# Two-block graph attention network with residual sums and layer normalisation

A Trainium2 kernel in raw Bass, and a series of changes to it. Each change is traced through the code, then its result is given.

The kernel counts edges with one-hot products, stores a mask of absent edges in `mask_dram`, and then runs seven attention phases `j` from 0 to 6 over ten tiles of 125 nodes, two tiles per trip. Phases 0 and 2 to 5 transpose and project the tiles in an "H" part and then aggregate them in a "G" part, while phases 1 and 6 have no "H" part: they aggregate, add a residual and normalise each row. TensorE forms transposes and products in PSUM, ScalarE copies the high parts and takes exponentials, VectorE forms the low parts, softmax terms and sums, and the GpSimd queue moves tiles between DRAM and the two-slot `nat` and `ring` buffers. All ordering is by hand, through counting semaphores such as `s_tr`, `s_nat`, `s_fin` and `s_xst`, so each engine's program order has to agree with the others' waits.

## The inputs

The reference program's inputs, by name, type and shape:

~~~text
x: float32 [1250, 768]
src: int32 [20000]
dst: int32 [20000]
L0_gnn_W1: float32 [768, 768]
L0_gnn_att_src1: float32 [768]
L0_gnn_att_dst1: float32 [768]
L0_gnn_b1: float32 [768]
L0_gnn_W2: float32 [768, 768]
L0_gnn_att_src2: float32 [768]
L0_gnn_att_dst2: float32 [768]
L0_gnn_b2: float32 [768]
L1_gnn_W1: float32 [768, 2048]
L1_gnn_a1_src: float32 [4, 512]
L1_gnn_a1_dst: float32 [4, 512]
L1_gnn_b1: float32 [2048]
L1_gnn_W2: float32 [2048, 768]
L1_gnn_a2_src: float32 [1, 768]
L1_gnn_a2_dst: float32 [1, 768]
L1_gnn_b2: float32 [768]
~~~

## The kernel

This version passes the check below. Parts that the changes do not touch are left out, as marked.

~~~python
import concourse.bass as bass
from concourse import mybir
from contextlib import ExitStack
N, E, D, HEADS, HID = 1250, 20000, 768, 4, 512
T = 125
NT = N // T
PAIRS = NT // 2
KD = D // 128
KH = HID // 128
HALF = D // 2
CP = 2 * T
CH = 4
EC = CH * T
NS = E // EC
NEG = -3.0e38
SLOPE = 0.2
EPS = 1e-5
AC = 2 * HEADS
HW0, HW1 = D + 2, HID + 2
NATT = 3 + HEADS
LAST = NATT - 1
def gnn(nc, x, src, dst, W1a, s1a, d1a, b1a, W2a, s2a, d2a, b2a, W1b, s1b, d1b, b1b, W2b, s2b, d2b, b2b, out):
    f32, f32r, bf16, f16 = mybir.dt.float32, mybir.dt.float32r, mybir.dt.bfloat16, mybir.dt.float16
    i32, u16 = mybir.dt.int32, mybir.dt.uint16
    ALU, ACT, AX = mybir.AluOpType, mybir.ActivationFunctionType, mybir.AxisListType
    ctx = ExitStack()
    with ctx:
        def sb(name, shape, dt):
            return ctx.enter_context(nc.sbuf_tensor(name, shape, dt))
        def sem(name):
            return ctx.enter_context(nc.semaphore(name))
        def pair(name):
            return [sem(name + "0"), sem(name + "1")]
        mask_dram = nc.dram_tensor("mask_dram", (N, N), bf16).ap()
        h2_dram = nc.dram_tensor("h2_dram", (N, D), f32).ap()
        x1_dram = nc.dram_tensor("x1_dram", (N, D), f32).ap()
        CT = sb("CT", [128, NT * N], u16)
# ... lines 38 to 43 left out
        P = sb("P", [128, NT, CP], f32)
# ... lines 45 to 58 left out
        started = sb("started", [128, 4], f32)
        wct = sb("wct", [128, 2], f32)
        M = sb("M", [128, NT], f32)
        asc = sb("asc", [128, 2, NT], f32)
        pc = sb("pc", [128, 4, 2], f32)
        col = sb("col", [128, 2, 6], f32)
        rstd = sb("rstd", [128, 2, 2], f32)
        expo = sb("expo", [128, 1], f32)
        tab = sb("tab", [1, 3 * NT], i32)
        h0_hi = hb[:, 0:NT * HW0].rearrange("p (s f) -> p s f", f=HW0)
        h0_lo = hb[:, NT * HW0:2 * NT * HW0].rearrange("p (s f) -> p s f", f=HW0)
        h1_hi = hb[:, 0:NT * HW1].rearrange("p (s f) -> p s f", f=HW1)
        h1_lo = hb[:, NT * HW1:2 * NT * HW1].rearrange("p (s f) -> p s f", f=HW1)
        TAIL = 2 * NT * HW1
        WA, WB, WC = KD * (D + 2), KD * (HID + AC), KH * (D + 2)
# ... lines 74 to 90 left out
        C = [arow[:, :], attv[:, :, :].rearrange("p n f -> p (n f)")[:, 0:N]]
# ... lines 92 to 95 left out
        ps_o = ctx.enter_context(nc.psum_tensor("ps_o", [128, 4, 512], f32))
        ps_h2 = ctx.enter_context(nc.psum_tensor("ps_h2", [128, 2, 512], f32))
        ps_t = ctx.enter_context(nc.psum_tensor("ps_t", [128, 512], f32))
        ps_a = ctx.enter_context(nc.psum_tensor("ps_a", [128, 512], f32))
# ... lines 100 to 119 left out
        FINAL = (1, LAST)
        def head(j): return j - 2 if 2 <= j < LAST else None
        def h_phase(j): return j not in FINAL
        def hw(j): return HID if head(j) is not None else D
        def ky(j): return KH if head(j) is not None else KD
        def tb(j): return 0 if j == 0 else 2 * NT + 2 * NT * head(j)
        def tg(j): return tb(j) + NT
        def ob(j): return {0: 0, 1: 2 * NT, LAST: 3 * NT + 2 * NT * HEADS}[j] if head(j) is None else 3 * NT + 2 * NT * head(j)
        def og(j): return ob(j) + (NT if h_phase(j) else 0)
        def ahead(j): return j > 2 and j != LAST
        def hh(j): return j * NT
        def h2b(j): return 0 if j == 0 else (1 + head(j)) * NT
        AS = {j: acol[0:T, min(j, 1) if j < 2 else (1 if j < LAST else 2), :, :] for j in range(NATT)}
# ... lines 133 to 160 left out
        EV = {e["key"]: e for e in events}
        def done(key): return EV[key]["first"] + EV[key]["n"]
        AT = {("H", 0): ("W1b_att1", "W2a_att", "W1b_att2"), ("G", 0): (None, "W1b_att3", "W1b_att0"), ("G", 1): (None, "W1b0", None)}
# ... lines 164 to 167 left out
        def weights_at(chunk, phase, j, i, u, points=(0, 1, 2), halves=False):
            at = AT.get((phase, j))
            if isinstance(at, str):
                if 1 in points and (u == 1 or halves) and not (isinstance(i, int) and i == PAIRS - 1):
                    chunk(at, i, None, *((u,) if halves else ()))
            elif at:
                if not isinstance(i, int):
                    if 1 in points:
                        chunk(at[1], i - 1, u)
                elif at[0 if i == 0 else 2]:
                    for c in [3 * u + point for point in points]:
                        chunk(at[0 if i == 0 else 2], c // 2, c % 2)
# ... lines 180 to 187 left out
        BIAS = [b1a, b2a] + [b1b] * HEADS + [b2b]
        ROUNDS = [(0, 4), (4, 4), (8, 2)]
        NROW = len(ROUNDS)
        def rl_final(j): return 0 if j == 1 else HEADS * PAIRS
        def rl_head(j): return head(j) * PAIRS
        BACK = [stage[0:T, 0, :], stage[0:T, 1, :], attv[0:T, 0, :], attv[0:T, 1, :], nat[0:T, 0, :], nat[0:T, 1, :]]
        def back(t): return ring[0:T, t % 2, :] if t >= NT - 2 else BACK[t % len(BACK)]
        def back_loads(j, t): return (0 if j == 1 else 1 + (t % len(BACK) < NT - 2 - len(BACK))) + t // len(BACK) + 1
        EARLY = 3
        def hst(j): return 0 if j == 0 else (1 + head(j)) * PAIRS
        def pairs(eng, body, after_first=None, before_last=None):
            body(0)
            if after_first:
                after_first()
            with eng.Fori(1, PAIRS - 1, 1) as i:
                body(i)
            if before_last:
                before_last()
            body(PAIRS - 1)
        def rows(i, u): return bass.ds(i * CP + u * T, T)
# ... lines 208 to 210 left out
        def _(sp):
            sp.dma_start(dst_i, dst.rearrange("(c e) -> c e", e=EC)).then_inc(s_edges, 16)
            sp.dma_start(src_i, src.rearrange("(c e) -> c e", e=EC)).then_inc(s_edges, 16)
            def chunk(key, h, q):
                ev = EV[key]
                w, c = ev["width"], number(ev, h, q)
                if ev["att"] and isinstance(h, int) and c == 0:
                    vectors(ev)
                g = ev["first"] + c
                if not isinstance(h, int) or not ev["ring"] or (ev["prev"] and not ev["prev"]["ring"]):
                    sp.wait_ge(s_wlo, g)
                elif g >= 2:
                    sp.wait_ge(s_wlo, g - 1)
                rows_ = bass.ds(128 * (ev["k0"] + c), 128)
                sp.dma_start(stage[:, q or 0, 0:w], ev["w"][rows_, ev["c0"]:ev["c0"] + w]).then_inc(s_wst[q or 0], 16)
# ... lines 226 to 295 left out
            for u in range(2):
                sp.wait_ge(s_hst[u], 16 * (1 + HEADS) * PAIRS)
                sp.wait_ge(s_xst[u], 16 * 2 * PAIRS)
        @block.gpsimd
        def _(pool):
            g = nc.gpsimd
            g.memset(ident[:, :], 0.0).then_inc(s_iota, 1)
            g.memset(edge[0:NT, 20:30], 1.0).then_inc(s_iota, 1)
            g.memset(ones[:, :], 1.0)
            g.memset(expo[:, :], -0.5)
            g.memset(zeros[:, :], 0.0)
            g.iota(iota[:, :], pattern=[[1, N]], base=0, channel_multiplier=0, allow_small_or_imprecise_dtypes=True)
            g.iota(selfcol[:, :], pattern=[[T, NT]], base=0, channel_multiplier=1, allow_small_or_imprecise_dtypes=True)
            g.iota(edge[:, 0:NT], pattern=[[T, NT]], base=0, channel_multiplier=0, allow_small_or_imprecise_dtypes=True)
            g.iota(edge[:, 10:11], pattern=[[1, 1]], base=-NS, channel_multiplier=1, allow_small_or_imprecise_dtypes=True)
            g.iota(edge[:, 11:12], pattern=[[1, 1]], base=1, channel_multiplier=1, allow_small_or_imprecise_dtypes=True)
            pool.wait_ge(s_iota, 2)
            g.affine_select(out=ident[:, :], in_=ident[:, :], compare_op=ALU.not_equal, fill=1.0, base=0,
                            pattern=[[-1, 128]], channel_multiplier=1)
            g.affine_select(out=edge[0:NT, 20:30], in_=edge[0:NT, 20:30], compare_op=ALU.is_gt, fill=0.0, base=0,
                            pattern=[[1, NT]], channel_multiplier=-1).then_inc(s_const, 1)
            def load_tile(srcd, j, i, u):
                t = tb(j) + 2 * i + u
                if not (j == 0 and isinstance(i, int) and i == 0):
                    if not (j == 2 and isinstance(i, int) and i == 0):
                        pool.wait_ge(s_tr, 2 * (t - 1))
                pool.dma_start(nat[0:T, u, :], srcd[rows(i, u), :]).then_inc(s_nat[u], 16)
            def h2_load(j, i, u):
                pool.wait_ge(s_hst[u], 16 * (hst(j) + i))
                pool.dma_start(ring[0:T, u, :], h2_dram[rows(i, u), :]).then_inc(s_rl[u], 16)
            def h2_store(j, i, u):
                pool.wait_ge(s_h2ev, h2b(j) + 2 * i + u + 1)
                pool.dma_start(h2_dram[rows(i, u), :], ring[0:T, u, :]).then_inc(s_hst[u], 16)
            for u in range(2):
                load_tile(x, 0, 0, u)
            for j in range(NATT):
                f = NT * (j == LAST)
                if h_phase(j):
                    pairs(pool, lambda i: [load_tile(x if j == 0 else x1_dram, j, i, u) for u in range(2)
                                           if not (isinstance(i, int) and i == 0)])
                    more = head(j) is not None and head(j) > 0
                    if more:
                        for u in range(2):
                            h2_load(j, 0, u)
                    def step(i):
                        for u in range(2):
# ... lines 342 to 347 left out
                else:
                    def res_load(i, u):
                        if isinstance(i, int) and i == 0:
                            pool.wait_ge(s_split, f + NT)
                            pool.wait_ge(s_hst[u], 16 * (hst(j - 1) + PAIRS))
                        pool.dma_start(ring[0:T, u, :], (x if j == 1 else x1_dram)[rows(i, u), :]).then_inc(s_rl[u], 16)
                    for u in range(2):
                        res_load(0, u)
                    def finish(i):
                        for u in range(2):
                            n = f + 2 * i + u
                            pool.wait_ge(s_var, n + 1)
                            g.tensor_tensor(rstd[0:T, u, 0:1], col[0:T, u, 5:6], expo[0:T, :], ALU.pow).then_inc(s_pow, 1)
                            pool.wait_ge(s_pow, 2 * n + 1)
                            g.tensor_tensor(rstd[0:T, u, 1:2], col[0:T, u, 3:4], rstd[0:T, u, 0:1], ALU.mult).then_inc(s_pow, 1)
                            last = isinstance(i, int) and i == PAIRS - 1
                            if not last:
                                res_load(i + 1, u)
                            elif j == 1 and u == 1:
                                next_block(0)
                            pool.wait_ge(s_fin, n + 1)
                            pool.dma_start((x1_dram if j == 1 else out)[rows(i, u), :], nat[0:T, u, :]).then_inc(s_xst[u], 16)
                    def next_block(u):
                        pool.wait_ge(s_xst[u], 16 * PAIRS)
                        load_tile(x1_dram, 2, 0, u)
                    pairs(pool, finish)
                    if j == 1:
                        next_block(1)
        @block.scalar
        def _(act):
            a = nc.scalar.activation
            def chunk(key, h, q):
                ev = EV[key]
                c = number(ev, h, q)
                if ev["hi"] is None:
                    return
                if isinstance(h, int) and c == 0:
                    free(key)
                act.wait_ge(s_wst[q or 0], 16 * (ev["slot_first"][q or 0] + h + 1))
                o = ev["hi"][:, c, 0:ev["width"]] if isinstance(h, int) else \
                    ev["hi"][:, bass.ds(c, 1), 0:ev["width"]].rearrange("p a f -> p (a f)")
                a(o, stage[:, q or 0, 0:ev["width"]], ACT.Copy).then_inc(s_whi, 1)
            def free(key):
                if w_free(key):
                    act.wait_ge(s_tuse, w_free(key))
                if key == "W2b0":
                    act.wait_ge(s_agg, 2 * NT)
            def free_before_loop(phase, j):
                at = AT.get((phase, j))
                if at and not isinstance(at, str) and at[1] and EV[at[1]]["hi"] is not None:
                    free(at[1])
            def transposed(t, u, K, func, rounds=(0, 1)):
                n = K // 2
                for r in rounds:
                    act.wait_ge(s_tr, 2 * t + r + 1)
                    if r == 0 and not (isinstance(t, int) and t < 2):
                        act.wait_ge(s_tuse, t - 1)
                    a(tr_hi[:, u, n * r:n * (r + 1), :], ps_t[:, 0:n * T].rearrange("p (k n) -> p k n", n=T), func)\
                        .then_inc(s_thi, 1)
            def h_tile(j, i, u):
                t = tb(j) + 2 * i + u
                w = hw(j)
                h = h0_hi if w == D else h1_hi
                act.wait_ge(s_tuse, t + 1)
                if w == D:
                    o = h[0:T, tile_of(i, u), 0:D].rearrange("p a (b f) -> p (a b) f", b=2)
                    a(o, ps_o[0:T, 2 * u:2 * u + 2, 0:HALF], ACT.Copy).then_inc(s_hhi, 1)
                else:
                    o = h[0:T, tile_of(i, u), 0:w].rearrange("p a (b f) -> p (a b) f", b=2)
                    a(o, ps_o[0:T, 2 * u:2 * u + 2, 0:w // 2], ACT.Copy).then_inc(s_hhi, 1)
            def row(j, k):
                rr = NROW * j + k
                t0, n = ROUNDS[k]
                act.wait_ge(s_row, rr + 1)
                a(arow[0:T, T * t0:T * (t0 + n)], ps_h2[0:T, rr % 2, 0:T * n], ACT.Copy).then_inc(s_rev, 1)
            def pair_row(j, i):
                act.wait_ge(s_prow, PAIRS * j + i + 1)
                if not (isinstance(i, int) and i == 0 and j == 0):
                    act.wait_ge(s_arg, NT * (PAIRS * j + i))
                a(prow[0:T, :, :], ps_a[0:T, 0:2 * CP].rearrange("p (a c) -> p a c", a=2), ACT.Copy).then_inc(s_prev, 1)
            def exps(j, i, half):
                for s in range(PAIRS * half, PAIRS * (half + 1)):
                    act.wait_ge(s_arg, NT * (PAIRS * j + i) + s + 1)
                    a(P[0:T, s, :], P[0:T, s, :], ACT.Exp, bias=asc[0:T, 1, s:s + 1]).then_inc(s_exp, 1)
            def p_high(j, i, u):
                p = NT * j + 2 * i + u
                act.wait_ge(s_p, NT * (PAIRS * j + i + 1))
                if not (isinstance(i, int) and i == 0 and j == 0):
                    act.wait_ge(s_agg, p - 1)
                a(p_hi[0:T, u, :, :], P[0:T, :, T * u:T * (u + 1)], ACT.Copy).then_inc(s_phi, 1)
            def split_high(j, tiles):
                for t in tiles:
                    if t == 0:
                        act.wait_ge(s_agg, NT * j)
                    if t < NT - 2:
                        act.wait_ge(s_back[t % len(BACK)], 16 * back_loads(j, t))
                    else:
                        act.wait_ge(s_h2ev, h2b(j - 1) + t + 1)
                    a(h0_hi[0:T, t, 0:D], back(t), ACT.Copy).then_inc(s_hhi, 1)
            def normalised(j, i, u):
                f = NT * (j == LAST) + 2 * i + u
                act.wait_ge(s_pow, 2 * f + 2)
                a(nat[0:T, u, :], nat[0:T, u, :], ACT.Identity, scale=rstd[0:T, u, 0:1], bias=rstd[0:T, u, 1:2]).then_inc(s_fin, 1)
            def evac(j, i, u):
                n = NT * j + 2 * i + u
                if j in FINAL:
                    f = NT * (j == LAST) + 2 * i + u
                    act.wait_ge(s_mean, f + 1)
                    a(junk[0:T, :], nat[0:T, u, :], ACT.Square, bias=col[0:T, u, 3:4], accum_out=col[0:T, u, 4:5])\
                        .then_inc(s_sq, 1)
                elif head(j) is not None:
                    act.wait_ge(s_oev, og(j) + 2 * i + u + 1)
                    a(junk[0:T, 0:HID], nat[0:T, u, 0:HID], ACT.Exp).then_inc(s_eexp, 1)
            def aggregate(j):
                if not ahead(j):
# ... lines 463 to 471 left out
                def body(i):
                    peeled = isinstance(i, int)
                    more = not (peeled and i == PAIRS - 1)
                    for u, before in ((0, (i - 1, 1)), (1, (i, 0))):
                        has = not (peeled and i == 0 and u == 0)
                        tt = tg(j) + 2 * before[0] + before[1] if j not in FINAL and has else None
                        if j in FINAL:
                            if not (peeled and i == 0):
                                normalised(j, i - 1, u)
                            if u == 0 and more:
                                pair_row(j, i + 1)
                            if has:
                                evac(j, *before)
                            if more:
                                exps(j, i + 1, u)
                            if u == 1 and more:
                                p_high(j, i + 1, 0)
                                p_high(j, i + 1, 1)
                            weights_at(chunk, "G", j, i, u)
                            continue
                        if has:
                            evac(j, *before)
                        if tt is not None:
                            transposed(tt, before[1], ky(j), func, (0,))
                        if u == 1 and more:
                            exps(j, i + 1, 1)
                        if u == 0 and more:
                            pair_row(j, i + 1)
                        if tt is not None:
                            transposed(tt, before[1], ky(j), func, (1,))
                        weights_at(chunk, "G", j, i, u)
                        if u == 0 and more:
                            exps(j, i + 1, 0)
                        if u == 1 and more:
                            p_high(j, i + 1, 0)
                            p_high(j, i + 1, 1)
                pairs(act, body, lambda: free_before_loop("G", j))
                if j in FINAL:
                    normalised(j, PAIRS - 1, 0)
                evac(j, PAIRS - 1, 1)
                if j in FINAL:
                    normalised(j, PAIRS - 1, 1)
                if j not in FINAL:
                    transposed(tg(j) + NT - 1, 1, ky(j), func)
            def counts_out(t):
                for r, (t0, n) in enumerate(ROUNDS):
                    rr = 3 * t + r
                    act.wait_ge(s_ctr, rr + 1)
                    a(CT3[0:T, t0:t0 + n, T * t:T * (t + 1)],
                      ps_ct[r][0:T, 0:n * T].rearrange("p (n c) -> p n c", c=T), ACT.Copy).then_inc(s_ctev, 1)
            for c in range(KD):
                chunk("W1a", c // 2, c % 2)
            for t in range(NT):
                if t >= 2:
                    act.wait_ge(s_mk, t - 1)
                act.wait_ge(s_cdone, t + 1)
                a(C[t % 2][0:T, :], ps_c[0:T, 0:N], ACT.Copy).then_inc(s_cev, 1)
                if t:
                    counts_out(t - 1)
            counts_out(NT - 1)
            for j in range(NATT):
                if h_phase(j):
                    for r in range(2):
                        transposed(tb(j), 0, KD, ACT.Copy, (r,))
                        if ahead(j):
                            row(j, r)
                    if ahead(j):
                        row(j, 2)
                    def body(i):
                        for u in range(2):
                            if not (isinstance(i, int) and i == PAIRS - 1 and u == 1):
                                transposed(tb(j) + 2 * i + u + 1, 1 - u, KD, ACT.Copy)
                            weights_at(chunk, "H", j, i, u)
                            if ahead(j) and isinstance(i, int) and i == PAIRS - 1:
                                if u == 0:
                                    pair_row(j, 0)
                                    exps(j, 0, 0)
                                    h_tile(j, i, u)
                                else:
                                    exps(j, 0, 1)
                                    h_tile(j, i, u)
                            else:
                                h_tile(j, i, u)
                                if not ahead(j) and isinstance(i, int) and i == PAIRS - 1 and u == 1:
                                    row(j, 0)
# ... lines 557 to 567 left out
        def _(dve):
# ... lines 569 to 609 left out
            def low(t, u, K, relu, rounds=(0, 1)):
                n = K // 2
                for r in rounds:
                    dve.wait_ge(s_thi, 2 * t + r + 1)
                    o = tr_lo[:, u, n * r:n * (r + 1), :]
                    p = ps_t[:, 0:n * T].rearrange("p (k n) -> p k n", n=T)
                    h = tr_hi[:, u, n * r:n * (r + 1), :].bitcast(f32)
                    if relu:
                        v.scalar_tensor_tensor(out=o, in0=p, scalar=0.0, in1=h, op0=ALU.max, op1=ALU.subtract)\
                            .then_inc(s_tlo, 1)
                    else:
                        v.tensor_tensor(o, p, h, ALU.subtract).then_inc(s_tlo, 1)
            def h_low(j, i, u):
# ... lines 623 to 628 left out
                else:
                    def v2(t): return t[0:T, tile_of(i, u), 0:w].rearrange("p a (b f) -> p (a b) f", b=2)
                    v.tensor_tensor(v2(h1_lo), ps_o[0:T, 2 * u:2 * u + 2, 0:w // 2], v2(h1_hi).bitcast(f32),
                                    ALU.subtract).then_inc(s_oev, 1)
            def a_cols(j, where, i, u):
                if where == "H":
# ... lines 635 to 642 left out
            def diag(j, k):
# ... lines 644 to 648 left out
                v.tensor_tensor(o, ident[0:T, 0:T].unsqueeze(1).broadcast_to([T, n, T]),
                                as_of(j)[:, t0:t0 + n].unsqueeze(2).broadcast_to([T, n, T]), ALU.mult).then_inc(s_diag, 1)
            def scaled(j):
                if j:
                    dve.wait_ge(s_arg, NT * PAIRS * j)
                    dve.wait_ge(s_exp, NT * PAIRS * j)
                v.tensor_scalar(asc[0:T, 0, :], as_of(j), 1.0 - SLOPE, None, ALU.mult)
                v.tensor_scalar(asc[0:T, 1, :], as_of(j), SLOPE, None, ALU.mult).then_inc(s_as, 1)
            def maxes(j, i, u):
                n = NT * j + 2 * i + u
                if isinstance(i, int) and i == 0 and u == 0:
                    dve.wait_ge(s_rev, NROW * (j + 1))
                dve.wait_ge(s_ml[u], 16 * (PAIRS * j + i + 1))
                v.memset(started[0:T, u:u + 1], 0.0)
                v.tensor_tensor_reduce(out=mask[0:T, u, :], in0=arow[0:T, :], in1=mask[0:T, u, :],
                                       scale=1.0, scalar=NEG, op0=ALU.add, op1=ALU.max,
                                       accum_out=mtile[0:T, u:u + 1]).then_inc(s_mx, 1)
                if ahead(j):
                    dve.wait_ge(s_mx, n + 1)
                    v.tensor_copy(M[0:T, tile_of(i, u)], mtile[0:T, u:u + 1]).then_inc(s_mcol, 1)
            def pair_cols(j, i):
                n = 4 * (PAIRS * j + i)
                two = bass.ds(2 * i, 2)
                if ahead(j):
                    dve.wait_ge(s_mcol, NT * (j - 3) + 2 * i + 2)
                    mx = M[0:T, two]
                else:
                    dve.wait_ge(s_mx, NT * j + 2 * i + 2)
                    mx = mtile[0:T, :]
                ad = ad_of(j)[:, two]
                v.tensor_tensor(pc[0:T, 0, :], ad, mx, ALU.add).then_inc(s_pc, 1)
                dve.wait_ge(s_pc, n + 1)
                v.scalar_tensor_tensor(out=pc[0:T, 1, :], in0=pc[0:T, 0, :], scalar=SLOPE, in1=pc[0:T, 0, :], op0=ALU.mult, op1=ALU.max)\
                    .then_inc(s_pc, 1)
                dve.wait_ge(s_pc, n + 2)
                v.tensor_tensor(pc[0:T, 2, :], ad, pc[0:T, 1, :], ALU.subtract).then_inc(s_pc, 1)
                v.scalar_tensor_tensor(out=pc[0:T, 3, :], in0=ad, scalar=SLOPE, in1=pc[0:T, 1, :], op0=ALU.mult, op1=ALU.subtract)\
                    .then_inc(s_pc, 1)
            def pair_diag(j, i):
                n = PAIRS * j + i
                dve.wait_ge(s_pc, 4 * n + 4)
                if isinstance(i, int) and i == 0:
                    dve.wait_ge(s_row, NROW * (j + 1))
                else:
                    dve.wait_ge(s_plo, NT * j + 2 * i)
                v.tensor_tensor(flatP[0:T, 0:2 * CP].rearrange("p (n c) -> p n c", c=T),
                                ident[0:T, 0:T].unsqueeze(1).broadcast_to([T, 4, T]),
                                pc[0:T, 2:4, :].rearrange("p a c -> p (a c)").unsqueeze(2).broadcast_to([T, 4, T]), ALU.mult)\
                    .then_inc(s_pdiag, 1)
# ... lines 698 to 715 left out
            def norm(j, i, u):
# ... lines 717 to 732 left out
                v.scalar_tensor_tensor(out=v3(nat[0:T, u, 0:2 * w]), in0=ps_o[0:T, 2 * u:2 * u + 2, 0:w], scalar=col[0:T, u, 1:2],
                                       in1=v3(brow[0:T, 0:2 * w]), op0=ALU.mult, op1=ALU.add).then_inc(s_oev, 1)
            def split_low(j, tiles):
                if j in FINAL:
                    for t in tiles:
                        dve.wait_ge(s_hhi, hh(j) + t + 1)
                        v.tensor_tensor(h0_lo[0:T, t, 0:D], back(t), h0_hi[0:T, t, 0:D].bitcast(f32), ALU.subtract).then_inc(s_split, 1)
            def stage1(j, i, u):
                norm(j, i, u)
                if j in FINAL:
# ... lines 743 to 745 left out
                    v.scalar_tensor_tensor(out=nat[0:T, u, :], in0=nat[0:T, u, :], scalar=1.0, in1=ring[0:T, u, :],
                                           op0=ALU.mult, op1=ALU.add, accum_out=col[0:T, u, 2:3]).then_inc(s_sum, 1)
                    dve.wait_ge(s_sum, f + 1)
                    v.tensor_scalar(col[0:T, u, 3:4], col[0:T, u, 2:3], -1.0 / D, None, ALU.mult).then_inc(s_mean, 1)
            def stage2(j, i, u):
                if j in FINAL:
                    f = NT * (j == LAST) + 2 * i + u
                    dve.wait_ge(s_sq, f + 1)
                    v.tensor_scalar(col[0:T, u, 5:6], col[0:T, u, 4:5], 1.0 / D, EPS, ALU.mult, ALU.add).then_inc(s_var, 1)
                elif head(j) is not None:
                    e = NT * (j - 2) + 2 * i + u
                    dve.wait_ge(s_eexp, e + 1)
                    v.tensor_scalar(junk[0:T, 0:HID], junk[0:T, 0:HID], 1.0, -1.0, ALU.min, ALU.add).then_inc(s_emin, 1)
                    dve.wait_ge(s_emin, e + 1)
                    v.scalar_tensor_tensor(out=nat[0:T, u, 0:HID], in0=nat[0:T, u, 0:HID], scalar=0.0, in1=junk[0:T, 0:HID],
                                           op0=ALU.max, op1=ALU.add).then_inc(s_y, 1)
            def stage3(j, i, u, rounds=(0, 1)):
                if j not in FINAL:
                    low(tg(j) + 2 * i + u, u, ky(j), j == 0, rounds)
            def stage4(j, i, u):
                if j in FINAL:
                    return
                t = tg(j) + 2 * i + u
                dve.wait_ge(s_tuse, t + 1)
                a_cols(j, "G", i, u)
                if head(j):
                    dve.wait_ge(s_rl[u], 16 * (rl_head(j) + i + 1))
                    r3 = ring[0:T, u, :].rearrange("p (b f) -> p b f", b=2)
                    v.tensor_tensor(r3, r3, ps_h2[0:T, :, 0:HALF], ALU.add).then_inc(s_h2ev, 1)
                else:
                    if not (isinstance(i, int) and i == 0 and j == 0):
# ... lines 777 to 883 left out
            v.tensor_scalar(ed(30, 40), ed(0, NT), ed(13, 14), None, ALU.is_le)
            v.tensor_scalar(ed(40, 50), ed(0, NT), float(T - 1), ed(12, 13), ALU.add, ALU.is_ge).then_inc(s_prep, 1)
            dve.wait_ge(s_prep, 2)
            v.tensor_tensor(ed(30, 40), ed(30, 40), ed(40, 50), ALU.mult).then_inc(s_prep, 1)
            dve.wait_ge(s_prep, 3)
            v.tensor_scalar(ed(40, 50), ed(30, 40), ed(10, 11), None, ALU.mult)
            v.tensor_scalar(ed(50, 60), ed(30, 40), ed(11, 12), None, ALU.mult).then_inc(s_prep, 1)
            dve.wait_ge(s_etr, 1)
            v.tensor_copy(ecol[0:T], ps_t[0:T, 0:2 * CH * NS].rearrange("p (q c) -> p q c", q=2 * CH)).then_inc(s_ecol, 1)
            dve.wait_ge(s_ltr, 1)
            ps_lim = ps_a
            v.tensor_reduce(out=ed(14, 15, NT), in_=ps_lim[0:NT, 0:NS], axis=AX.X, op=ALU.min)
            v.tensor_reduce(out=ed(15, 16, NT), in_=ps_lim[0:NT, NS:2 * NS], axis=AX.X, op=ALU.max).then_inc(s_prep, 1)
            dve.wait_ge(s_prep, 5)
            v.tensor_scalar(ed(14, 15, NT), ed(14, 15, NT), float(NS), float(NS - 1), ALU.add, ALU.min).then_inc(s_prep, 1)
            dve.wait_ge(s_prep, 6)
            v.scalar_tensor_tensor(out=ed(15, 16, NT), in0=ed(14, 15, NT), scalar=1.0, in1=ed(15, 16, NT), op0=ALU.add, op1=ALU.max)\
                .then_inc(s_prep, 1)
            dve.wait_ge(s_prep, 7)
            v.tensor_tensor(ed(16, 17, NT), ed(15, 16, NT), ed(14, 15, NT), ALU.subtract).then_inc(s_prep, 1)
            dve.wait_ge(s_tabps, 1)
            v.tensor_copy(edge[0:1, 20:30], ps_a[0:1, 192:192 + NT])
# ... lines 906 to 908 left out
            v.scalar_tensor_tensor(out=tab[0:1, 2 * NT:3 * NT], in0=edge[0:1, 20:30], scalar=float(NS), in1=edge[0:1, 30:40],
                                   op0=ALU.add, op1=ALU.subtract).then_inc(s_tab, 1)
            for c in range(KD):
                chunk("W1a", c // 2, c % 2)
            v.memset(h0_hi[0:T, :, D:D + 2].bitcast(f32), 1.0)
            v.memset(h0_lo[0:T, :, D:D + 2].bitcast(f32), 0.0).then_inc(s_ones, 1)
            dve.wait_ge(s_tab, 1)
            def from_counts(t):
                dve.wait_ge(s_cev, t + 1)
                if t >= 2:
                    dve.wait_ge(s_mst[t % 2], 16 * (t // 2))
                v.tensor_scalar(mask[0:T, t % 2, :], C[t % 2][0:T, :], 0.5, NEG, ALU.is_lt, ALU.mult).then_inc(s_mk, 1)
            dve.wait_ge(s_ecol, 1)
            for t in range(NT):
                lo = dve.value_load(tab[0:1, t:t + 1], min_val=0, max_val=NS - 1)
                hi = dve.value_load(tab[0:1, NT + t:NT + t + 1], min_val=1, max_val=NS)
                sh = dve.value_load(tab[0:1, 2 * NT + t:2 * NT + t + 1], min_val=1, max_val=NS * NT)
                with dve.Fori(lo, hi, 1) as c:
# ... lines 927 to 929 left out
                        v.tensor_scalar(oh_src[q][0:T, :], iota[0:T, :], ecol[0:T, CH + q, bass.ds(c, 1)], None, ALU.is_equal)\
                            .then_inc(s_oh, 1)
                if t:
                    dve.wait_ge(s_cdone, t)
                v.tensor_scalar(oh_dst[CH][0:T, 0:T], iota[0:T, T * t:T * (t + 1)], selfcol[0:T, t:t + 1], None, ALU.is_equal)
                v.tensor_scalar(oh_src[CH][0:T, :], iota[0:T, :], selfcol[0:T, t:t + 1], None, ALU.is_equal).then_inc(s_self, 1)
                if t:
                    from_counts(t - 1)
            from_counts(NT - 1)
            for j in range(NATT):
                if h_phase(j):
                    if j == 2:
                        dve.wait_ge(s_agg, 2 * NT)
                        v.memset(h1_hi[0:T, :, HID:HID + 2].bitcast(f32), 1.0)
                        v.memset(h1_lo[0:T, :, HID:HID + 2].bitcast(f32), 0.0).then_inc(s_ones, 1)
# ... lines 945 to 947 left out
                        low(tb(j), 0, KD, False, (r,))
                    if ahead(j):
                        diag(j, 2)
                        scaled(j)
                    def body(i):
                        for u in range(2):
                            nxt = () if isinstance(i, int) and i == PAIRS - 1 and u == 1 else (0, 1)
                            low(tb(j) + 2 * i + u + 1, 1 - u, KD, False, nxt[0:1])
                            last = isinstance(i, int) and i == PAIRS - 1
                            if ahead(j) and not last:
                                maxes(j, i, u)
                            if ahead(j) and last and u == 0:
                                pair_cols(j, 0)
                                pair_diag(j, 0)
                            weights_at(chunk, "H", j, i, u, (0,))
                            low(tb(j) + 2 * i + u + 1, 1 - u, KD, False, nxt[1:2])
                            weights_at(chunk, "H", j, i, u, (1,), True)
                            if ahead(j):
                                if last and u == 0:
                                    args(j, 0, 0)
                                if last and u == 1:
                                    args(j, 0, 1)
                                    counts(j, 0, 0)
                                    counts(j, 0, 1)
                                h_low(j, i, u)
                            else:
                                dve.wait_ge(s_hhi, hh(j) + 2 * i + u + 1)
                                a_cols(j, "H", i, u)
                                h_low(j, i, u)
                            weights_at(chunk, "H", j, i, u, (2,))
                            if not ahead(j) and last:
                                diag(j, u)
# ... lines 980 to 993 left out
        def _(pe):
            mm = nc.tensor.matmul
            def transposes(t, u, K, ready, r):
                n = K // 2
                if r == 0:
                    ready()
                if not (isinstance(t, int) and t == 0 and r == 0):
                    pe.wait_ge(s_tlo, 2 * t + r)
                else:
                    pe.wait_ge(s_ctev, 3 * NT)
                for k in range(n):
                    kk = n * r + k
                    ins = nc.tensor.transpose(ps_t[:, T * k:T * (k + 1)], nat[0:T, u, 128 * kk:128 * (kk + 1)], ident[0:T, 0:T])
                ins.then_inc(s_tr, 1)
            def product(o, K, u, w_hi, w_lo, parts, between={}):
                for k in range(K):
                    for a_, b_, st, sp_ in ((tr_hi, w_hi, k == 0, False), (tr_hi, w_lo, False, False), (tr_lo, w_hi, False, k == K - 1)):
                        for b, (c0, c1) in enumerate(parts):
                            ins = mm(o[:, b, 0:c1 - c0], a_[:, u, k, :], b_[:, k, c0:c1], start=st, stop=sp_)
                    if k in between:
                        between[k]()
                    if k == K - 1:
                        ins.then_inc(s_tuse, 1)
# ... lines 1017 to 1032 left out
            def row(j, k):
                rr = NROW * j + k
                n = ROUNDS[k][1]
                pe.wait_ge(s_diag, rr + 1)
                if rr >= 2:
                    pe.wait_ge(s_rev, rr - 1)
                if k == 0:
                    if j == 0:
                        pe.wait_ge(s_ctev, 3 * NT)
                    else:
                        pe.wait_ge(s_h2ev, h2b(j - 1) + NT if j != 2 else NT)
                mm(ps_h2[0:T, rr % 2, 0:n * T], ones[0:T, :], flatP[0:T, 500 * k:500 * k + n * T],
                   start=True, stop=True).then_inc(s_row, 1)
            def pair_row(j, i):
                n = PAIRS * j + i
                pe.wait_ge(s_pdiag, n + 1)
                if not (isinstance(i, int) and i == 0 and j == 0):
                    pe.wait_ge(s_prev, n)
                mm(ps_a[0:T, 0:2 * CP], ones[0:T, :], flatP[0:T, 0:2 * CP], start=True, stop=True).then_inc(s_prow, 1)
# ... lines 1052 to 1086 left out
            BANKS = ((0, 512), (512, 1024), (1024, N))
# ... lines 1088 to 1118 left out
            for j in range(NATT):
                if h_phase(j):
# ... lines 1121 to 1124 left out
                    def nat_ready(i, u):
                        return lambda: pe.wait_ge(s_nat[u], 16 * (n_nat + i + 1))
                    def h_tile(i, u):
                        t, o = tb(j) + 2 * i + u, ob(j) + 2 * i + u
                        first = isinstance(i, int) and i == 0
                        pe.wait_ge(s_tlo, 2 * t + 2)
                        if first and u == 0:
                            pe.wait_ge(s_wlo, done({0: "W1a"}.get(j, "W1b%d" % (head(j) or 0))))
                            if j == 0:
                                pe.wait_ge(s_cev, NT)
                            else:
                                pe.wait_ge(s_hcol, 4)
                        if not (j == 0 and first):
                            pe.wait_ge(s_oev, o - 1)
                        between = {}
                        if not (isinstance(i, int) and i == PAIRS - 1 and u == 1):
                            nxt = (i, 1) if u == 0 else (i + 1, 0)
                            between = {0: lambda: transposes(t + 1, 1 - u, KD, nat_ready(*nxt), 0),
                                       3: lambda: transposes(t + 1, 1 - u, KD, None, 1)}
                        if ahead(j) and isinstance(i, int) and i == PAIRS - 1 and u == 0:
                            between[4] = lambda: pair_row(j, 0)
                        if not ahead(j) and isinstance(i, int) and i == PAIRS - 1 and u == 1:
                            between[4] = lambda: row(j, 0)
                        product(ps_o[0:T, 2 * u:2 * u + 2], KD, u, hi, lo, parts, between)
                    for r in range(2):
                        transposes(tb(j), 0, KD, nat_ready(0, 0), r)
                        if ahead(j):
# ... lines 1152 to 1154 left out
                    def body(i):
                        h_tile(i, 0)
                        h_tile(i, 1)
# ... lines 1158 to 1165 left out
                else:
                    for k in range(3):
                        row(j, k)
                    pair_row(j, 0)
                pe.wait_ge(s_ones, {0: 1, 1: 1, LAST: 3}.get(j, 2))
                def body(i):
                    peeled = isinstance(i, int)
                    more = not (peeled and i == PAIRS - 1)
                    for u, b in ((0, (i - 1, 1)), (1, (i, 0))):
                        has = j not in FINAL and not (peeled and i == 0 and u == 0)
                        between = {}
                        if has:
                            tt = tg(j) + 2 * b[0] + b[1]
                            between[4] = lambda: transposes(tt, b[1], ky(j), y_ready(j, *b), 0)
                            between[8 if j == 0 else 7] = lambda: transposes(tt, b[1], ky(j), None, 1)
                        if u == 0 and more:
                            between[5 if j in FINAL else 6] = lambda: pair_row(j, i + 1)
                        sum_tile(j, i, u, between)
                        if has and not (peeled and i == PAIRS - 1 and u == 1):
                            next_h(j, *b)
# ... lines 1186 to 1191 left out
_INS = ["x", "src", "dst",
        "L0_gnn_W1", "L0_gnn_att_src1", "L0_gnn_att_dst1", "L0_gnn_b1", "L0_gnn_W2", "L0_gnn_att_src2", "L0_gnn_att_dst2", "L0_gnn_b2",
        "L1_gnn_W1", "L1_gnn_a1_src", "L1_gnn_a1_dst", "L1_gnn_b1", "L1_gnn_W2", "L1_gnn_a2_src", "L1_gnn_a2_dst", "L1_gnn_b2"]
def kernel(**inputs):
# ... lines 1196 to 1201 left out
    for name in _INS:
        a = np.ascontiguousarray(inputs[name])
        arrays["in_" + name] = a
        args.append(nc.dram_tensor("in_" + name, a.shape, mb.dt.from_np(a.dtype), kind="ExternalInput").ap())
    args.append(nc.dram_tensor("out_0", (N, D), mb.dt.float32, kind="ExternalOutput").ap())
# ... lines 1207 to 1210 left out
~~~

## The check

Each version is built for the chip and then run in the instruction-level simulator with its race detector on. The run must end, and the outputs must be finite and agree with the reference within bounds. A version can fail by a data race (a PSUM bank conflict among them), a semaphore race, a deadlock, NaN or inf, wrong values, a read of memory that it has not written, or a refusal by the build. The simulator fills memory that was never written with NaN and refuses most reads of bytes that still belong to an earlier tile.

## Change 1, to the kernel above

~~~diff
--- before.py
+++ after.py
@@ -12,7 +12,7 @@
 CH = 4
 EC = CH * T
 NS = E // EC
-NEG = -3.0e38
+BIG = 3.0e38
 SLOPE = 0.2
 EPS = 1e-5
 AC = 2 * HEADS
@@ -64,6 +64,7 @@
         col = sb("col", [128, 2, 6], f32)
         rstd = sb("rstd", [128, 2, 2], f32)
         expo = sb("expo", [128, 1], f32)
+        big = sb("big", [128, 1], f32)
         tab = sb("tab", [1, 3 * NT], i32)
         h0_hi = hb[:, 0:NT * HW0].rearrange("p (s f) -> p s f", f=HW0)
         h0_lo = hb[:, NT * HW0:2 * NT * HW0].rearrange("p (s f) -> p s f", f=HW0)
@@ -303,6 +304,7 @@
             g.memset(edge[0:NT, 20:30], 1.0).then_inc(s_iota, 1)
             g.memset(ones[:, :], 1.0)
             g.memset(expo[:, :], -0.5)
+            g.memset(big[:, :], BIG)
             g.memset(zeros[:, :], 0.0)
             g.iota(iota[:, :], pattern=[[1, N]], base=0, channel_multiplier=0, allow_small_or_imprecise_dtypes=True)
             g.iota(selfcol[:, :], pattern=[[T, NT]], base=0, channel_multiplier=1, allow_small_or_imprecise_dtypes=True)
@@ -519,8 +521,14 @@
                     act.wait_ge(s_ctr, rr + 1)
                     a(CT3[0:T, t0:t0 + n, T * t:T * (t + 1)],
                       ps_ct[r][0:T, 0:n * T].rearrange("p (n c) -> p n c", c=T), ACT.Copy).then_inc(s_ctev, 1)
+            def mask_out(t):
+                if t >= 2:
+                    act.wait_ge(s_mst[t % 2], 16 * (t // 2))
+                act.wait_ge(s_cev, t + 1)
+                a(mask[0:T, t % 2, :], C[t % 2][0:T, :], ACT.Relu, scale=-BIG, bias=big[0:T, 0:1]).then_inc(s_mk, 1)
             for c in range(KD):
                 chunk("W1a", c // 2, c % 2)
+            act.wait_ge(s_const, 1)
             for t in range(NT):
                 if t >= 2:
                     act.wait_ge(s_mk, t - 1)
@@ -528,6 +536,7 @@
                 a(C[t % 2][0:T, :], ps_c[0:T, 0:N], ACT.Copy).then_inc(s_cev, 1)
                 if t:
                     counts_out(t - 1)
+                mask_out(t)
             counts_out(NT - 1)
             for j in range(NATT):
                 if h_phase(j):
@@ -540,13 +549,15 @@
                     def body(i):
                         for u in range(2):
                             if not (isinstance(i, int) and i == PAIRS - 1 and u == 1):
-                                transposed(tb(j) + 2 * i + u + 1, 1 - u, KD, ACT.Copy)
+                                transposed(tb(j) + 2 * i + u + 1, 1 - u, KD, ACT.Copy, (0,))
+                                if ahead(j) and isinstance(i, int) and i == PAIRS - 1:
+                                    pair_row(j, 0)
+                                transposed(tb(j) + 2 * i + u + 1, 1 - u, KD, ACT.Copy, (1,))
                             weights_at(chunk, "H", j, i, u)
                             if ahead(j) and isinstance(i, int) and i == PAIRS - 1:
                                 if u == 0:
-                                    pair_row(j, 0)
+                                    h_tile(j, i, u)
                                     exps(j, 0, 0)
-                                    h_tile(j, i, u)
                                 else:
                                     exps(j, 0, 1)
                                     h_tile(j, i, u)
@@ -661,7 +672,7 @@
                 dve.wait_ge(s_ml[u], 16 * (PAIRS * j + i + 1))
                 v.memset(started[0:T, u:u + 1], 0.0)
                 v.tensor_tensor_reduce(out=mask[0:T, u, :], in0=arow[0:T, :], in1=mask[0:T, u, :],
-                                       scale=1.0, scalar=NEG, op0=ALU.add, op1=ALU.max,
+                                       scale=1.0, scalar=-BIG, op0=ALU.subtract, op1=ALU.max,
                                        accum_out=mtile[0:T, u:u + 1]).then_inc(s_mx, 1)
                 if ahead(j):
                     dve.wait_ge(s_mx, n + 1)
@@ -913,11 +924,6 @@
             v.memset(h0_hi[0:T, :, D:D + 2].bitcast(f32), 1.0)
             v.memset(h0_lo[0:T, :, D:D + 2].bitcast(f32), 0.0).then_inc(s_ones, 1)
             dve.wait_ge(s_tab, 1)
-            def from_counts(t):
-                dve.wait_ge(s_cev, t + 1)
-                if t >= 2:
-                    dve.wait_ge(s_mst[t % 2], 16 * (t // 2))
-                v.tensor_scalar(mask[0:T, t % 2, :], C[t % 2][0:T, :], 0.5, NEG, ALU.is_lt, ALU.mult).then_inc(s_mk, 1)
             dve.wait_ge(s_ecol, 1)
             for t in range(NT):
                 lo = dve.value_load(tab[0:1, t:t + 1], min_val=0, max_val=NS - 1)
@@ -933,9 +939,6 @@
                     dve.wait_ge(s_cdone, t)
                 v.tensor_scalar(oh_dst[CH][0:T, 0:T], iota[0:T, T * t:T * (t + 1)], selfcol[0:T, t:t + 1], None, ALU.is_equal)
                 v.tensor_scalar(oh_src[CH][0:T, :], iota[0:T, :], selfcol[0:T, t:t + 1], None, ALU.is_equal).then_inc(s_self, 1)
-                if t:
-                    from_counts(t - 1)
-            from_counts(NT - 1)
             for j in range(NATT):
                 if h_phase(j):
                     if j == 2:
@@ -951,14 +954,14 @@
                         scaled(j)
                     def body(i):
                         for u in range(2):
+                            if ahead(j) and isinstance(i, int) and i == PAIRS - 1 and u == 0:
+                                pair_cols(j, 0)
+                                pair_diag(j, 0)
                             nxt = () if isinstance(i, int) and i == PAIRS - 1 and u == 1 else (0, 1)
                             low(tb(j) + 2 * i + u + 1, 1 - u, KD, False, nxt[0:1])
                             last = isinstance(i, int) and i == PAIRS - 1
                             if ahead(j) and not last:
                                 maxes(j, i, u)
-                            if ahead(j) and last and u == 0:
-                                pair_cols(j, 0)
-                                pair_diag(j, 0)
                             weights_at(chunk, "H", j, i, u, (0,))
                             low(tb(j) + 2 * i + u + 1, 1 - u, KD, False, nxt[1:2])
                             weights_at(chunk, "H", j, i, u, (1,), True)
@@ -1142,7 +1145,7 @@
                             between = {0: lambda: transposes(t + 1, 1 - u, KD, nat_ready(*nxt), 0),
                                        3: lambda: transposes(t + 1, 1 - u, KD, None, 1)}
                         if ahead(j) and isinstance(i, int) and i == PAIRS - 1 and u == 0:
-                            between[4] = lambda: pair_row(j, 0)
+                            between[2] = lambda: pair_row(j, 0)
                         if not ahead(j) and isinstance(i, int) and i == PAIRS - 1 and u == 1:
                             between[4] = lambda: row(j, 0)
                         product(ps_o[0:T, 2 * u:2 * u + 2], KD, u, hi, lo, parts, between)
~~~

The change builds the mask on ScalarE in `mask_out` with a Relu, makes `maxes` subtract it, and moves `pair_row(j, 0)` and its neighbours earlier in the last "H" pair. Two things are to be checked: whether `mask` is 0 for every positive count and `BIG` for zero wherever it is read, and whether all engines take `pair_row(j, 0)` and the transpose rounds in a compatible order.

`mask_out` takes Relu of `C[t % 2]` times `-BIG` plus `big`. `BIG` is 3.0e38 and the largest fp32 value is about 3.4e38. Count 0 gives 3.0e38 and count 1 gives 0. With 2000 edges spread at random over a tile's 125 * 1250 cells, about 13 cells hold count 2. There the product, rounded on its own, is -6.0e38, which overflows to minus infinity, and adding 3.0e38 leaves it infinite. `C[0]` is `arow`, so `mask_out(0)` already forms non-finite scaled and biased values from it. The Trainium skill's page "ScalarE: Activation LUTs" gives the chip one fused multiply-add with a single rounding, so there count 2 stays at -3.0e38 and does no harm; count 3 overflows even so.

In the last "H" pair, TensorE runs round 0 at k = 0, `pair_row(j, 0)` at k = 2 and round 1 at k = 3. ScalarE takes the same three in that order, and VectorE issues `pair_diag` before either `low` round. These orders agree, but `mask_out` breaks first, before any attention phase.

Verdict: it produces NaN or inf.

Result: the version produced NaN or inf.

~~~text
NonfiniteError: dt.float32@arow_set:[[1250, 125], [1, 1250]]_scaled_and_biased has 10 nonfinite elements, 0.0063999999999999994%
~~~

## Change 2, to the kernel above

~~~diff
--- before.py
+++ after.py
@@ -317,8 +317,7 @@
             def load_tile(srcd, j, i, u):
                 t = tb(j) + 2 * i + u
                 if not (j == 0 and isinstance(i, int) and i == 0):
-                    if not (j == 2 and isinstance(i, int) and i == 0):
-                        pool.wait_ge(s_tr, 2 * (t - 1))
+                    pool.wait_ge(s_tr, 2 * (t - 1))
                 pool.dma_start(nat[0:T, u, :], srcd[rows(i, u), :]).then_inc(s_nat[u], 16)
             def h2_load(j, i, u):
                 pool.wait_ge(s_hst[u], 16 * (hst(j) + i))
@@ -476,12 +475,12 @@
                         has = not (peeled and i == 0 and u == 0)
                         tt = tg(j) + 2 * before[0] + before[1] if j not in FINAL and has else None
                         if j in FINAL:
-                            if not (peeled and i == 0):
-                                normalised(j, i - 1, u)
                             if u == 0 and more:
                                 pair_row(j, i + 1)
                             if has:
                                 evac(j, *before)
+                            if not (peeled and i == 0):
+                                normalised(j, *((i - 1, 0) if u == 0 else (i - 1, 1)))
                             if more:
                                 exps(j, i + 1, u)
                             if u == 1 and more:
@@ -506,10 +505,9 @@
                             p_high(j, i + 1, 0)
                             p_high(j, i + 1, 1)
                 pairs(act, body, lambda: free_before_loop("G", j))
+                evac(j, PAIRS - 1, 1)
                 if j in FINAL:
                     normalised(j, PAIRS - 1, 0)
-                evac(j, PAIRS - 1, 1)
-                if j in FINAL:
                     normalised(j, PAIRS - 1, 1)
                 if j not in FINAL:
                     transposed(tg(j) + NT - 1, 1, ky(j), func)
~~~

The change makes `load_tile` wait on `s_tr` for the first pair of `j == 2` too, and places `normalised` after `evac` in the final phases. Two things are to be checked: whether `s_tr` reaches `2 * (t - 1)` before `next_block` needs it, and whether the new order leaves no cycle through `s_mean`, `s_fin` and `s_xst` over the `nat` slots.

`tb(2)` is 20, so the two loads of `next_block` wait for `s_tr` at 38 and 40. Phase 0 transposes ten "H" and ten "G" tiles in two rounds each, 40 increments. ScalarE ends `aggregate(0)` with `transposed(tg(j) + NT - 1, 1, ky(j), func)`, which waits for 2 * 19 + 2 = 40. Its phase 1 `evac` calls come later, and their `s_sq` leads through `s_var` to `finish`, which holds `next_block`. Both waits are already met there.

In trip i ScalarE takes `evac` (i-1, 1), `normalised` (i-1, 0), `evac` (i, 0), `normalised` (i-1, 1). Tile (i, 0) reuses slot 0 after the store of (i-1, 0), whose `s_fin` has just been raised. Tile (i-1, 1) reuses slot 1 after (i-2, 1), normalised in trip i-1. `finish` issues `res_load(i + 1, u)` before its own `s_fin` wait, so the residuals do not hang on it. After the loop, `evac` of (4, 1) needs no store later than pair 3's, and then both `normalised` calls bring `s_fin` to 10. Besides the `s_tr` wait already met, `next_block(0)` needs no store beyond slot 0's fifth. No circle remains.

Verdict: it passes the check.

Result: the version passed the check.

## Change 3, on top of change 2

This one passes the check and is taken as given; a later change starts from it.

~~~diff
--- before.py
+++ after.py
@@ -62,7 +62,7 @@
         asc = sb("asc", [128, 2, NT], f32)
         pc = sb("pc", [128, 4, 2], f32)
         col = sb("col", [128, 2, 6], f32)
-        rstd = sb("rstd", [128, 2, 2], f32)
+        rstd = sb("rstd", [128, 2], f32)
         expo = sb("expo", [128, 1], f32)
         tab = sb("tab", [1, 3 * NT], i32)
         h0_hi = hb[:, 0:NT * HW0].rearrange("p (s f) -> p s f", f=HW0)
@@ -325,13 +325,14 @@
             def h2_store(j, i, u):
                 pool.wait_ge(s_h2ev, h2b(j) + 2 * i + u + 1)
                 pool.dma_start(h2_dram[rows(i, u), :], ring[0:T, u, :]).then_inc(s_hst[u], 16)
-            for u in range(2):
-                load_tile(x, 0, 0, u)
             for j in range(NATT):
                 f = NT * (j == LAST)
                 if h_phase(j):
+                    if j == 2:
+                        for u in range(2):
+                            pool.wait_ge(s_xst[u], 16 * PAIRS)
                     pairs(pool, lambda i: [load_tile(x if j == 0 else x1_dram, j, i, u) for u in range(2)
-                                           if not (isinstance(i, int) and i == 0)])
+                                           if not (ahead(j) and isinstance(i, int) and i == 0)])
                     more = head(j) is not None and head(j) > 0
                     if more:
                         for u in range(2):
@@ -356,22 +357,12 @@
                         for u in range(2):
                             n = f + 2 * i + u
                             pool.wait_ge(s_var, n + 1)
-                            g.tensor_tensor(rstd[0:T, u, 0:1], col[0:T, u, 5:6], expo[0:T, :], ALU.pow).then_inc(s_pow, 1)
-                            pool.wait_ge(s_pow, 2 * n + 1)
-                            g.tensor_tensor(rstd[0:T, u, 1:2], col[0:T, u, 3:4], rstd[0:T, u, 0:1], ALU.mult).then_inc(s_pow, 1)
-                            last = isinstance(i, int) and i == PAIRS - 1
-                            if not last:
+                            g.tensor_tensor(rstd[0:T, u:u + 1], col[0:T, u, 5:6], expo[0:T, :], ALU.pow).then_inc(s_pow, 1)
+                            if not (isinstance(i, int) and i == PAIRS - 1):
                                 res_load(i + 1, u)
-                            elif j == 1 and u == 1:
-                                next_block(0)
                             pool.wait_ge(s_fin, n + 1)
                             pool.dma_start((x1_dram if j == 1 else out)[rows(i, u), :], nat[0:T, u, :]).then_inc(s_xst[u], 16)
-                    def next_block(u):
-                        pool.wait_ge(s_xst[u], 16 * PAIRS)
-                        load_tile(x1_dram, 2, 0, u)
                     pairs(pool, finish)
-                    if j == 1:
-                        next_block(1)
         @block.scalar
         def _(act):
             a = nc.scalar.activation
@@ -443,10 +434,6 @@
                     else:
                         act.wait_ge(s_h2ev, h2b(j - 1) + t + 1)
                     a(h0_hi[0:T, t, 0:D], back(t), ACT.Copy).then_inc(s_hhi, 1)
-            def normalised(j, i, u):
-                f = NT * (j == LAST) + 2 * i + u
-                act.wait_ge(s_pow, 2 * f + 2)
-                a(nat[0:T, u, :], nat[0:T, u, :], ACT.Identity, scale=rstd[0:T, u, 0:1], bias=rstd[0:T, u, 1:2]).then_inc(s_fin, 1)
             def evac(j, i, u):
                 n = NT * j + 2 * i + u
                 if j in FINAL:
@@ -479,8 +466,6 @@
                                 pair_row(j, i + 1)
                             if has:
                                 evac(j, *before)
-                            if not (peeled and i == 0):
-                                normalised(j, *((i - 1, 0) if u == 0 else (i - 1, 1)))
                             if more:
                                 exps(j, i + 1, u)
                             if u == 1 and more:
@@ -506,9 +491,6 @@
                             p_high(j, i + 1, 1)
                 pairs(act, body, lambda: free_before_loop("G", j))
                 evac(j, PAIRS - 1, 1)
-                if j in FINAL:
-                    normalised(j, PAIRS - 1, 0)
-                    normalised(j, PAIRS - 1, 1)
                 if j not in FINAL:
                     transposed(tg(j) + NT - 1, 1, ky(j), func)
             def counts_out(t):
@@ -762,6 +744,10 @@
                     low(tg(j) + 2 * i + u, u, ky(j), j == 0, rounds)
             def stage4(j, i, u):
                 if j in FINAL:
+                    f = NT * (j == LAST) + 2 * i + u
+                    dve.wait_ge(s_pow, f + 1)
+                    v.tensor_scalar(nat[0:T, u, :], nat[0:T, u, :], col[0:T, u, 3:4], rstd[0:T, u:u + 1], ALU.add, ALU.mult)\
+                        .then_inc(s_fin, 1)
                     return
                 t = tg(j) + 2 * i + u
                 dve.wait_ge(s_tuse, t + 1)
~~~

## Change 4, on top of change 2

~~~diff
--- before.py
+++ after.py
@@ -325,8 +325,6 @@
             def h2_store(j, i, u):
                 pool.wait_ge(s_h2ev, h2b(j) + 2 * i + u + 1)
                 pool.dma_start(h2_dram[rows(i, u), :], ring[0:T, u, :]).then_inc(s_hst[u], 16)
-            for u in range(2):
-                load_tile(x, 0, 0, u)
             for j in range(NATT):
                 f = NT * (j == LAST)
                 if h_phase(j):
@@ -475,12 +473,12 @@
                         has = not (peeled and i == 0 and u == 0)
                         tt = tg(j) + 2 * before[0] + before[1] if j not in FINAL and has else None
                         if j in FINAL:
+                            if not (peeled and i == 0):
+                                normalised(j, i - 1, u)
                             if u == 0 and more:
                                 pair_row(j, i + 1)
                             if has:
                                 evac(j, *before)
-                            if not (peeled and i == 0):
-                                normalised(j, *((i - 1, 0) if u == 0 else (i - 1, 1)))
                             if more:
                                 exps(j, i + 1, u)
                             if u == 1 and more:
@@ -505,9 +503,10 @@
                             p_high(j, i + 1, 0)
                             p_high(j, i + 1, 1)
                 pairs(act, body, lambda: free_before_loop("G", j))
+                if j in FINAL:
+                    normalised(j, PAIRS - 1, 0)
                 evac(j, PAIRS - 1, 1)
                 if j in FINAL:
-                    normalised(j, PAIRS - 1, 0)
                     normalised(j, PAIRS - 1, 1)
                 if j not in FINAL:
                     transposed(tg(j) + NT - 1, 1, ky(j), func)
@@ -538,13 +537,15 @@
                     def body(i):
                         for u in range(2):
                             if not (isinstance(i, int) and i == PAIRS - 1 and u == 1):
-                                transposed(tb(j) + 2 * i + u + 1, 1 - u, KD, ACT.Copy)
+                                transposed(tb(j) + 2 * i + u + 1, 1 - u, KD, ACT.Copy, (0,))
+                                if ahead(j) and isinstance(i, int) and i == PAIRS - 1:
+                                    pair_row(j, 0)
+                                transposed(tb(j) + 2 * i + u + 1, 1 - u, KD, ACT.Copy, (1,))
                             weights_at(chunk, "H", j, i, u)
                             if ahead(j) and isinstance(i, int) and i == PAIRS - 1:
                                 if u == 0:
-                                    pair_row(j, 0)
+                                    h_tile(j, i, u)
                                     exps(j, 0, 0)
-                                    h_tile(j, i, u)
                                 else:
                                     exps(j, 0, 1)
                                     h_tile(j, i, u)
@@ -949,14 +950,14 @@
                         scaled(j)
                     def body(i):
                         for u in range(2):
+                            if ahead(j) and isinstance(i, int) and i == PAIRS - 1 and u == 0:
+                                pair_cols(j, 0)
+                                pair_diag(j, 0)
                             nxt = () if isinstance(i, int) and i == PAIRS - 1 and u == 1 else (0, 1)
                             low(tb(j) + 2 * i + u + 1, 1 - u, KD, False, nxt[0:1])
                             last = isinstance(i, int) and i == PAIRS - 1
                             if ahead(j) and not last:
                                 maxes(j, i, u)
-                            if ahead(j) and last and u == 0:
-                                pair_cols(j, 0)
-                                pair_diag(j, 0)
                             weights_at(chunk, "H", j, i, u, (0,))
                             low(tb(j) + 2 * i + u + 1, 1 - u, KD, False, nxt[1:2])
                             weights_at(chunk, "H", j, i, u, (1,), True)
@@ -1140,7 +1141,7 @@
                             between = {0: lambda: transposes(t + 1, 1 - u, KD, nat_ready(*nxt), 0),
                                        3: lambda: transposes(t + 1, 1 - u, KD, None, 1)}
                         if ahead(j) and isinstance(i, int) and i == PAIRS - 1 and u == 0:
-                            between[4] = lambda: pair_row(j, 0)
+                            between[2] = lambda: pair_row(j, 0)
                         if not ahead(j) and isinstance(i, int) and i == PAIRS - 1 and u == 1:
                             between[4] = lambda: row(j, 0)
                         product(ps_o[0:T, 2 * u:2 * u + 2], KD, u, hi, lo, parts, between)
~~~

The change removes the opening `load_tile(x, 0, 0, u)` loop, returns `normalised` to its place before `evac`, and moves `pair_row(j, 0)` earlier in the last "H" pair. Two things are to be checked: whether `s_nat` reaches the count that `nat_ready` awaits for the first pair of `j == 0`, and whether all engines order `pair_row(j, 0)` and the transpose rounds compatibly.

`pairs` calls `body(0)` first, and the list given to it still carries `if not (isinstance(i, int) and i == 0)`, so trip 0 of phase 0 issues no load. The pair-0 loads of `x` stood in the removed loop. The next load is `load_tile(x, 0, i, 0)` at i = 1, where t = 2, and it first waits for `s_tr` at 2 * (2 - 1) = 2. TensorE opens phase 0 with `transposes(tb(j), 0, KD, nat_ready(0, 0), r)`. At r = 0 its `ready()` asks `s_nat[0]` for one load, 16, and the count is 0.

That closes a circle. The GpSimd queue needs two transpose rounds before it issues a load, and TensorE needs a load before it transposes. ScalarE's `transposed` then waits for `s_tr` at 1, and VectorE's `low` waits for `s_thi` behind it.

The moved `pair_row(j, 0)` is consistent: TensorE has round 0, the row and round 1 at k = 0, 2 and 3, ScalarE has the same order, and VectorE's `pair_diag` precedes both `low` rounds. Those steps belong to phases 3 to 5, which are not reached.

Verdict: it deadlocks.

Result: the version deadlocked.

~~~text
DeadlockException: Deadlock detected!
simulate(): machine quiescent with 13 timeline(s) still parked — deadlock:
  Core 0: PE waits for PL, PL waits for PE.
  The program has branches, so an instruction said to be still to come may never run.
  Core 0: PE is stuck at I-9981 (EventSemaphore, just before kernel.py:1005): s_nat0 (Sem129) is 0 and must be >= 16. PL I-781 (DMACopy, kernel.py:321) would add 16, but comes 1 instruction after I-15793, where PL is stuck; 13 more instructions would add to it.
  Core 0: PL is stuck at I-15793 (FusedRegOps, just before kernel.py:321): s_tr (Sem131) is 0 and must be >= 2. PE I-9984 (Matmult, kernel.py:1005) would add 1, but comes 3 instructions after I-9981, where 
~~~

## Change 5, to the kernel above

~~~diff
--- before.py
+++ after.py
@@ -506,11 +506,7 @@
                             p_high(j, i + 1, 0)
                             p_high(j, i + 1, 1)
                 pairs(act, body, lambda: free_before_loop("G", j))
-                if j in FINAL:
-                    normalised(j, PAIRS - 1, 0)
                 evac(j, PAIRS - 1, 1)
-                if j in FINAL:
-                    normalised(j, PAIRS - 1, 1)
                 if j not in FINAL:
                     transposed(tg(j) + NT - 1, 1, ky(j), func)
             def counts_out(t):
@@ -544,9 +540,8 @@
                             weights_at(chunk, "H", j, i, u)
                             if ahead(j) and isinstance(i, int) and i == PAIRS - 1:
                                 if u == 0:
-                                    pair_row(j, 0)
+                                    h_tile(j, i, u)
                                     exps(j, 0, 0)
-                                    h_tile(j, i, u)
                                 else:
                                     exps(j, 0, 1)
                                     h_tile(j, i, u)
@@ -951,14 +946,14 @@
                         scaled(j)
                     def body(i):
                         for u in range(2):
+                            if ahead(j) and isinstance(i, int) and i == PAIRS - 1 and u == 0:
+                                pair_cols(j, 0)
+                                pair_diag(j, 0)
                             nxt = () if isinstance(i, int) and i == PAIRS - 1 and u == 1 else (0, 1)
                             low(tb(j) + 2 * i + u + 1, 1 - u, KD, False, nxt[0:1])
                             last = isinstance(i, int) and i == PAIRS - 1
                             if ahead(j) and not last:
                                 maxes(j, i, u)
-                            if ahead(j) and last and u == 0:
-                                pair_cols(j, 0)
-                                pair_diag(j, 0)
                             weights_at(chunk, "H", j, i, u, (0,))
                             low(tb(j) + 2 * i + u + 1, 1 - u, KD, False, nxt[1:2])
                             weights_at(chunk, "H", j, i, u, (1,), True)
@@ -1142,7 +1137,7 @@
                             between = {0: lambda: transposes(t + 1, 1 - u, KD, nat_ready(*nxt), 0),
                                        3: lambda: transposes(t + 1, 1 - u, KD, None, 1)}
                         if ahead(j) and isinstance(i, int) and i == PAIRS - 1 and u == 0:
-                            between[4] = lambda: pair_row(j, 0)
+                            between[2] = lambda: pair_row(j, 0)
                         if not ahead(j) and isinstance(i, int) and i == PAIRS - 1 and u == 1:
                             between[4] = lambda: row(j, 0)
                         product(ps_o[0:T, 2 * u:2 * u + 2], KD, u, hi, lo, parts, between)
~~~

The change drops the two `normalised` calls after the aggregation loop and ScalarE's `pair_row(j, 0)` in the last "H" pair, and moves the matching VectorE and TensorE steps earlier. Two things are to be checked: whether `s_fin` reaches the counts `finish` awaits for the last pair, and whether `prow` is filled and `s_prev` raised for pair 0 of each `ahead(j)` phase.

Inside the loop `normalised(j, i - 1, u)` is skipped in trip 0, so trips 1 to 4 normalise pairs 0 to 3 and raise `s_fin` to 8 in phase 1. For pair 4, `finish` has n = 8 at u = 0 and waits for 9 before its store. `next_block(0)` lies behind that wait, in the u = 1 step, so phase 2's first `nat` load is not issued. Phase 0's five loads left `s_nat[0]` at 80, and TensorE's `nat_ready(0, 0)` in phase 2 asks for a sixth, 96. ScalarE has moved on to `transposed(tb(j), 0, KD, ACT.Copy, (r,))` with t = 20, which waits for `s_tr` at 41 while phase 0's 20 tiles gave 40. Its next `normalised` is in phase 6. So the GpSimd queue waits for ScalarE, ScalarE for TensorE, and TensorE for the GpSimd queue.

The dropped `pair_row(j, 0)` is a second fault. In phase 3, TensorE's `pair_row(j, 1)` needs `s_prev` at 16, one more than phases 0 to 2 raise, and ScalarE's own `pair_row(j, 1)` waits for that product. Phase 2 stops first.

Verdict: it deadlocks.

Result: the version deadlocked.

~~~text
DeadlockException: Deadlock detected!
simulate(): machine quiescent with 9 timeline(s) still parked — deadlock:
  Core 0: ACT waits for PE, PE waits for PL, PL waits for ACT.
  The program has branches, so an instruction said to be still to come may never run.
  Core 0: ACT is stuck at I-2023 (EventSemaphore, just before kernel.py:405): s_tr (Sem131) is 40 and must be >= 41. PE I-11428 (Matmult, kernel.py:1001) would add 1, but comes 3 instructions after I-11425, where PE is stuck; 95 more instructions would add to it.
  Core 0: PE is stuck at I-11425 (EventSemaphore, just before kernel.py:1001): s_nat0 (Sem129) is 80 and must be >= 96. PL I-929 (DMACopy, kernel.py:322) would add 16, but comes 3 instructions after I-923, where PL is stuck; 11 more instructions would add to it.
[cut]
~~~

## Change 6, on top of change 3

~~~diff
--- before.py
+++ after.py
@@ -317,7 +317,8 @@
             def load_tile(srcd, j, i, u):
                 t = tb(j) + 2 * i + u
                 if not (j == 0 and isinstance(i, int) and i == 0):
-                    pool.wait_ge(s_tr, 2 * (t - 1))
+                    if not (j == 2 and isinstance(i, int) and i == 0):
+                        pool.wait_ge(s_tr, 2 * (t - 1))
                 pool.dma_start(nat[0:T, u, :], srcd[rows(i, u), :]).then_inc(s_nat[u], 16)
             def h2_load(j, i, u):
                 pool.wait_ge(s_hst[u], 16 * (hst(j) + i))
~~~

The change exempts the first pair of `j == 2` from the `s_tr` wait in `load_tile`. Two things are to be checked: whether the `s_xst` waits ahead of `pairs` alone ensure that every earlier access to both `nat` slots has ended before those loads, and whether the `s_tr` waits kept for later pairs still protect `nat` from being overwritten before its transposes finish.

Ahead of `pairs` the GpSimd queue waits for `s_xst[u]` at 16 * 5 = 80 for both slots, which is all five phase 1 stores per slot. Each store follows `s_fin`, raised by `stage4` after `s_pow`, which follows `s_var` and so `s_sq`, ScalarE's read of `nat`. The Trainium skill's page "DMA: Bandwidth & Descriptors" counts data as landed at the full increment, so at 80 the stores have finished too. Phase 0's transposes end at `s_tr` 40, which ScalarE awaits in `transposed(tg(j) + NT - 1, 1, ky(j), func)` before any phase 1 `evac`. The dropped waits, 38 and 40, were already true. The use of `nat` through `BACK` ends by `s_split`, which `res_load(0, u)` awaits.

For i from 1 to 4, t = 20 + 2 * i + u, and the kept wait is 2 * (t - 1). Tile t - 2, in the same slot, finishes its second round at exactly that count: for t = 22 it is 42, two rounds past 40. The loop's `i` is not a Python integer and the last is 4, so the exemption misses them all, and every overwrite follows its transposes.

Verdict: it passes the check.

Result: the version passed the check.
